# A change to a kernel

A Trainium2 kernel in raw Bass for eight cores. Each change is traced through the code before it is run; then its result is given, and at the end why.

## The inputs

From the reference program:

~~~python
kernel_name = 'mk_decoder_preln_d1_seqx_r8_8c12b9'
~~~

The reference program's inputs, by name, type and shape, before any split over the cores:

~~~text
x: float32 [8, 128, 512]
ctx_4096: float32 [8, 128, 512]
mask_BxSxS2_bk0: bool [8, 128, 128]
L0_attn_Wq: float32 [512, 512]
L0_attn_Wk: float32 [128, 512]
L0_attn_Wv: float32 [128, 512]
L0_attn_Wo: float32 [512, 512]
L0_xattn_position_bias: float32 [32, 128, 128]
L0_xattn_ln_weight: float32 [512]
L0_xattn_w_q: float32 [4096, 512]
L0_xattn_w_k: float32 [4096, 512]
L0_xattn_w_v: float32 [4096, 512]
L0_xattn_w_out: float32 [512, 4096]
L0_ffn_weight: float32 [512, 512]
L0_ffn_bias: float32 [512]
L0_ffn_lora_A: float32 [3, 16, 512]
L0_ffn_lora_B: float32 [3, 512, 16]
L0_ffn_lora_start_indices: int32 [4]
~~~

## The kernel

This version passes the check below.

~~~python
from contextlib import ExitStack
import concourse.bass as bass
from concourse import mybir
F32 = mybir.dt.float32
F32R = mybir.dt.float32r
U8 = mybir.dt.uint8
I32 = mybir.dt.int32
ALU = mybir.AluOpType
ACT = mybir.ActivationFunctionType
AX = mybir.AxisListType
CORES = 8
P = 128
D = 512
EC = D // P
EPS = 1e-5
MASKED = -1e30
SH, SKV, SD = 32, 8, 16
GR = SH // SKV
SPAD = 2 * SD
BLK = 2
TILES = SKV // BLK
STEPS = SKV
SSCALE = SD ** -0.5
XH, GH = 32, 4
GROUPS = XH // GH
WCOLS = EC * D
RANK = 48
LOW = 64
LROWS = LOW + RANK
PROJ = [(k, g) for g in range(GROUPS) for k in "KV"] + [("Q", g) for g in range(GROUPS)]
KQ = [p for p in PROJ if p[0] != "V"]
LOADS = [("SQ", 0), ("SKV", 0)] + PROJ[:2 * GROUPS - 4] + [("SO", 0)] + PROJ[2 * GROUPS - 4:2 * GROUPS + 4]
for _g in range(GROUPS):
    LOADS = LOADS + [("O", _g)] + [("Q", _g + 4)] * (_g + 4 < GROUPS)
SPLITS = [w for w in LOADS if w[0] in ("V", "O")]
SETS = 3
RING = 7
C_IDENT, C_CAUSAL, C_COSQ = 0, P, 2 * P
C_SINQ, C_COSK, C_SINK = C_COSQ + SD, C_COSQ + 2 * SD, C_COSQ + 3 * SD
NCONST = C_COSQ + 4 * SD
def build(nc, x, ctxt, loads, posbias, mask, lnw, ffn, ffn_bias, lora, starts, consts, out):
    with ExitStack() as ctx:
        def sb(name, shape, dt=F32, scope=ctx):
            return scope.enter_context(nc.sbuf_tensor(name, shape, dt))
        def sem(name):
            return ctx.enter_context(nc.semaphore(name))
        bank = [ctx.enter_context(nc.psum_tensor(f"bank{i}", [P, D], F32)) for i in range(8)]
        bP, bS, bT, bO, bJ, bW = bank[0:2], bank[2:4], bank[4], bank[5], bank[6], bank[7]
        bSS = [bank[2], bank[3], bank[6], bank[7]]
        bSUM = bank[3]
        bOT, bOUT, bL = bank[5], bank[6], bank[7]
        acc = sb("acc", [P, D])
        row = sb("row", [P, D])
        cst = sb("cst", [P, NCONST])
        ident, causal = cst[:, C_IDENT:C_IDENT + P], cst[:, C_CAUSAL:C_CAUSAL + P]
        cT = sb("cT", [P, D])
        cTH, cTL = sb("cTH", [P, D], F32R), sb("cTL", [P, D], F32R)
        ring = [sb(f"ring{i}", [P, WCOLS]) for i in range(RING)]
        WH = [sb(f"WH{i}", [P, WCOLS], F32R) for i in range(SETS)]
        WL = [sb(f"WL{i}", [P, WCOLS], F32R) for i in range(SETS)]
        xTH, xTL = sb("xTH", [P, D], F32R), sb("xTL", [P, D], F32R)
        xT = sb("xT", [P, D])
        KT = sb("KT", [P, XH * P])
        V = sb("V", [P, XH * P])
        qs = ExitStack()
        qpad, qT = sb("qpad", [P, SH * SPAD], scope=qs), sb("qT", [P, SH * SPAD], scope=qs)
        qs.close()
        ffn_w = sb("ffn_w", [P, WCOLS])
        wsum = sb("wsum", [P, D])[:]
        ps = ExitStack()
        sPT = [sb(f"sPT{i}", [P, D], scope=ps) for i in range(STEPS)]
        ps.close()
        pb = [sb(f"pb{i}", [P, GROUPS // 2 * D]) for i in range(2)]
        st6 = sb("st6", [P, 18])
        mv = sb("mv", [P, 6])
        veps, rstd = sb("veps", [P, 3]), sb("rstd", [P, 3])
        shift = sb("shift", [P, 1])
        rms, mhalf = sb("rms", [P, 1]), sb("mhalf", [P, 1])
        lnw_b, bias_b = sb("lnw_b", [P, D]), sb("bias_b", [P, D])
        mask8 = sb("mask8", [P, P], U8)
        madd, valid = sb("madd", [P, P]), sb("valid", [P, 1])
        lora_in = sb("lora_in", [LROWS, 2 * D + 2])
        la, lb, rowc = lora_in[:, 0:D], lora_in[:, D:2 * D], lora_in[:, 2 * D:2 * D + 2]
        lA, lBH, lBL = sb("lA", [LROWS, D], F32R), sb("lBH", [LROWS, D], F32R), sb("lBL", [LROWS, D], F32R)
        st_i, st_f = sb("st_i", [LROWS, 4], I32), sb("st_f", [LROWS, 4])
        cnt, coef = sb("cnt", [LROWS, 5]), sb("coef", [LROWS, 1])
        ones = madd
        sa = ExitStack()
        kpad, kT = sb("kpad", [P, SKV * SPAD], scope=sa), sb("kT", [P, SKV * SPAD], scope=sa)
        kr = [sb(f"kr{i}", [P, P], scope=sa) for i in range(2)]
        qr = [sb(f"qr{i}", [P, D], scope=sa) for i in range(2)]
        vpad = sb("vpad", [P, SKV * SPAD], scope=sa)
        sP = [sb(f"sP{i}", [P, D], scope=sa) for i in range(4)]
        smax = [sb(f"smax{i}", [P, 4], scope=sa) for i in range(4)]
        ssum, srec = sb("ssum", [P, SH], scope=sa), sb("srec", [P, SH], scope=sa)
        rx, rT, soT = (sb(n, [P, D], scope=sa) for n in ("rx", "rT", "soT"))
        sa.close()
        FH, FL = WH[len(SPLITS) % SETS], WL[len(SPLITS) % SETS]
        ca = ExitStack()
        QT = [sb(f"QT{i}", [P, D], scope=ca) for i in range(2)]
        cP = [sb(f"cP{i}", [P, D], scope=ca) for i in range(2)]
        PT = [sb(f"PT{i}", [P, D], scope=ca) for i in range(2)]
        OTH = [sb(f"OTH{i}", [P, D], F32R, ca) for i in range(2)]
        OTL = [sb(f"OTL{i}", [P, D], F32R, ca) for i in range(2)]
        cmax, csum, crec = ([sb(f"{n}{i}", [P, GH], scope=ca) for i in range(2)] for n in ("cmax", "csum", "crec"))
        ca.close()
        s_ring = [[sem(f"ring_loaded{i}_half{h}") for h in range(2)] for i in range(RING)]
        s_x, s_const, s_ctx, s_small, s_lora = (sem(n) for n in (
            "x_loaded", "consts_loaded", "ctx_loaded", "small_loaded", "lora_loaded"))
        s_lnw, s_bias, s_mask, s_ffn = (sem(n) for n in ("lnw_loaded", "bias_loaded", "mask_loaded", "ffn_loaded"))
        s_pb = [sem(f"posbias_loaded{i}") for i in range(2)]
        s_out = sem("out_stored")
        proj_done, kq_out, v_out = (sem(n) for n in ("projected", "kq_evacuated", "v_evacuated"))
        x_out = sem("x_evacuated")
        w_hi, w_lo_dve, w_lo_pool = sem("weights_high"), sem("weights_low_dve"), sem("weights_low_pool")
        ctx_hi, ctx_lo = sem("ctx_high"), sem("ctx_low")
        st_done, mv_done, ve_done, rstd_done = (sem(n) for n in ("stats", "moments", "var_eps", "rstd"))
        half_set, ms_step, rms_ready = sem("half_set"), sem("mean_square"), sem("rms_ready")
        xn_done, x_t = sem("x_normalised"), sem("x_transposed")
        hid, hadd = sem("hidden"), sem("hidden_added")
        p_sq, p_skv, q_part, q_rope, k_part, k_rope, v_self = (sem(n) for n in (
            "self_q", "self_kv", "q_part", "q_rope", "k_part", "k_rope", "self_v_evac"))
        pad_zero = sem("pads_zeroed")
        q_t, k_t, qt_dve, qt_act, kt_out = (sem(n) for n in (
            "q_transposed", "k_transposed", "qT_evac_dve", "qT_evac_act", "kT_evac"))
        s_s, s_add, s_max, s_exp, s_t, s_pt, s_pv = (sem(n) for n in (
            "s_scores", "s_masked", "s_max", "s_exp", "s_transposed", "s_pt_evac", "s_pv"))
        o_rec, o_rx, o_t, o_rt, o_norm, p_so, so_add = (sem(n) for n in (
            "o_recip", "o_recip_wide", "o_recip_transposed", "o_recip_evac", "o_norm", "self_out", "self_added"))
        valid_done, madd_done, bm_done = sem("valid_done"), sem("mask_add"), sem("bias_mask")
        c_s, c_add, c_max, c_exp, c_rec, c_rv, c_norm, c_t, c_pt, c_pv, c_ohi, c_olo, c_out = (sem(n) for n in (
            "c_scores", "c_added", "c_max", "c_exp", "c_recip", "c_recip_valid", "c_norm", "c_transposed", "c_pt_evac",
            "c_pv", "c_ohigh", "c_olow", "c_out"))
        co, co_done, l_zero, l_hi, l_lo, l_mm, weff_done = (sem(n) for n in (
            "coef", "lora_scaled", "lora_zeroed", "lora_high", "lora_low", "lora_mm", "weff_done"))
        bias_add, f_y, f_o = sem("bias_added"), sem("ffn_mm"), sem("ffn_sum")
        weff_hi, weff_lo = sem("weff_high"), sem("weff_low")
        out_hi, out_lo = sem("out_high"), sem("out_low")
        ones_set, w_sum, f_sum, shift_done, f_shift = (sem(n) for n in (
            "ones_set", "weff_summed", "ffn_column_sums", "shift", "ffn_shifted"))
        def at_least(eng, s, n):
            if n > 0:
                eng.wait_ge(s, n)
        def slot(w):
            i = LOADS.index(w)
            return ring[i % RING], s_ring[i % RING], 16 * (i // RING + 1)
        def blocks(ap, n=GH):
            return ap.rearrange("p (n t) -> p n t", n=n)
        def bcast(ap, n):
            return ap.unsqueeze(1).to_broadcast([P, n, ap.shape[1]])
        def parts(g):
            n = 2 if g == GROUPS - 1 else 1
            return [(g + i + 1, range(i * GH // n, (i + 1) * GH // n), (bT, bank[7])[i], (bank[2], bank[0])[i] if n > 1 else bOT)
                    for i in range(n)]
        def cols(heads):
            return slice(heads[0] * P, (heads[-1] + 1) * P)
        def wait_high(eng, w, h):
            eng.wait_ge(w_hi, 2 * SPLITS.index(w) + h + 1)
        def wait_low(eng, w, h):
            n = 2 * SPLITS.index(w) + h + 1
            eng.wait_ge(w_lo_dve, n)
            eng.wait_ge(w_lo_pool, n)
        def split_of(w):
            j = SPLITS.index(w)
            return WH[j % SETS], WL[j % SETS]
        def chunk(t, e, n=D):
            return t[:, e * n:(e + 1) * n]
        def width(kind):
            return 2 * SKV * SD if kind == "SKV" else D
        def low(eng, e_, w, e, done):
            j, n = SPLITS.index(w), width(w[0])
            r, _s, _n = slot(w)
            eng.wait_ge(w_hi, 2 * j + e // 2 + 1)
            e_.tensor_tensor(chunk(WL[j % SETS], e, n), chunk(r, e, n), chunk(WH[j % SETS], e, n).bitcast(F32), ALU.subtract)\
              .then_inc(done, 1)
        block = ctx.enter_context(nc.Block())
        @block.sync
        def _(sp):
            sp.dma_start(acc[:], x).then_inc(s_x, 16)
            sp.dma_start(cst[:], consts).then_inc(s_const, 16)
            for i, (kind, g) in enumerate(LOADS):
                if i >= RING:
                    w = LOADS[i - RING]
                    if w[0] in ("V", "O"):
                        wait_low(sp, w, 1)
                    elif w[0] in ("K", "Q"):
                        sp.wait_ge(proj_done, PROJ.index(w) + 1)
                    else:
                        sp.wait_ge({"SQ": p_sq, "SKV": p_skv, "SO": p_so}[w[0]], 1)
                r, s, _n = slot((kind, g))
                src = loads[kind]
                if kind in ("K", "V", "Q", "O"):
                    src = src[g]
                n = src.shape[1] // 2
                for h in range(2):
                    sp.dma_start(r[:, h * n:(h + 1) * n], src[:, h * n:(h + 1) * n]).then_inc(s[h], 16)
                if kind == "SKV":
                    sp.dma_start(cT[:], ctxt).then_inc(s_ctx, 16)
                if (kind, g) == ("K", 5):
                    sp.dma_start(lnw_b[:], lnw.partition_broadcast(P)).then_inc(s_lnw, 16)
                if kind == "SO":
                    sp.dma_start(mask8[:], mask).then_inc(s_mask, 16)
                if (kind, g) == ("Q", 0):
                    sp.wait_ge(s_pv, 1)
                    sp.dma_start(pb[0][:], posbias[0]).then_inc(s_pb[0], 16)
                if (kind, g) == ("Q", 2):
                    sp.dma_start(st_i[:], starts.partition_broadcast(LROWS)).then_inc(s_small, 16)
                    sp.dma_start(lora_in[:], lora).then_inc(s_lora, 16)
                if (kind, g) == ("O", 0):
                    sp.wait_ge(s_pv, 2)
                    sp.dma_start(pb[1][:], posbias[1]).then_inc(s_pb[1], 16)
                if (kind, g) == ("Q", 4):
                    sp.wait_ge(s_s, BLK)
                    sp.dma_start(ffn_w[:], ffn).then_inc(s_ffn, 16)
                if (kind, g) == ("Q", 6):
                    sp.dma_start(bias_b[:], ffn_bias.partition_broadcast(P)).then_inc(s_bias, 16)
            for i in range(2):
                c = slice(i * D // 2, (i + 1) * D // 2)
                sp.wait_ge(f_o, i + 1)
                sp.dma_start(out[:, c], acc[:, c]).then_inc(s_out, 16)
            sp.wait_ge(s_out, 2 * 16)
        @block.tensor
        def _(pe):
            mm = nc.tensor.matmul
            def transposes(src, dst, n, done):
                for e in range(n):
                    i = nc.tensor.transpose(dst[:, e * P:(e + 1) * P], src[:, e * P:(e + 1) * P], ident)
                i.then_inc(done, 1)
            def split_product(out_ap, w, done):
                H, L = split_of(w)
                pe.wait_ge(ctx_hi, 1)
                for e in range(EC):
                    if e % 2 == 0:
                        wait_high(pe, w, e // 2)
                    mm(out_ap, chunk(cTH, e, P), chunk(H, e), start=e == 0, stop=False)
                pe.wait_ge(ctx_lo, 1)
                for e in range(EC):
                    mm(out_ap, chunk(cTL, e, P), chunk(H, e), start=False, stop=False)
                for e in range(EC):
                    if e % 2 == 0:
                        wait_low(pe, w, e // 2)
                    i = mm(out_ap, chunk(cTH, e, P), chunk(L, e), start=False, stop=e == EC - 1)
                i.then_inc(done, 1)
            def plain_product(out_ap, w, lhsT, done):
                r, s, loaded = slot(w)
                n = width(w[0])
                for e in range(EC):
                    if e % 2 == 0:
                        pe.wait_ge(s[e // 2], loaded)
                    i = mm(out_ap, chunk(lhsT, e, P), chunk(r, e, n), start=e == 0, stop=e == EC - 1)
                i.then_inc(done, 1)
            def turned_product(out, w, rhs, done):
                r, s, loaded = slot(w)
                for e in range(EC):
                    if e % 2 == 0:
                        pe.wait_ge(s[e // 2], loaded)
                    for h in range(GH):
                        i = mm(chunk(out, h, P), chunk(r, e)[:, h * P:(h + 1) * P], chunk(rhs, e, P),
                               start=(e, h) == (0, 0), stop=(e, h) == (EC - 1, GH - 1))
                i.then_inc(done, 1)
            def project(kind, g):
                n = PROJ.index((kind, g))
                if n >= 2:
                    k, h = PROJ[n - 2]
                    if k == "V":
                        pe.wait_ge(v_out, h + 1)
                    else:
                        pe.wait_ge(kq_out, KQ.index((k, h)) + 1)
                if kind == "V":
                    split_product(bP[n % 2][:], (kind, g), proj_done)
                elif kind == "K":
                    pe.wait_ge(s_ctx, 16)
                    turned_product(bP[n % 2], (kind, g), cT, proj_done)
                else:
                    pe.wait_ge(x_out, 2)
                    turned_product(bP[n % 2], (kind, g), xT, proj_done)
            def lora_product(e):
                pe.wait_ge(l_hi, 2)
                pe.wait_ge(l_lo, 2)
                if e == 0:
                    pe.wait_ge(so_add, 1)
                at_least(pe, weff_done, e)
                mm(bL[:], chunk(lA, e, P), lBH[:], start=True, stop=False)
                mm(bL[:], chunk(lA, e, P), lBL[:], start=False, stop=True).then_inc(l_mm, 1)
            def self_turn():
                pe.wait_ge(q_rope, 1)
                for i in range(2):
                    transposes(qpad[:, i * D:(i + 1) * D], bS[i], 4, q_t)
                pe.wait_ge(k_rope, 1)
                transposes(kpad, bJ, BLK, k_t)
            def s_scores(b):
                if b == 0:
                    pe.wait_ge(qt_dve, 1)
                    pe.wait_ge(qt_act, 1)
                    pe.wait_ge(kt_out, 1)
                    pe.wait_ge(q_part, 3)
                else:
                    pe.wait_ge(s_add, TILES * b)
                for r in range(GR):
                    for j in range(TILES):
                        rows = slice(SPAD * j, SPAD * (j + 1))
                        i = mm(bSS[j][:, r * P:(r + 1) * P], chunk(qT, BLK * r + b, P)[rows], chunk(kT, b, P)[rows],
                               start=True, stop=True)
                i.then_inc(s_s, 1)
            def s_probs_t(G):
                pe.wait_ge(s_exp, G + 1)
                at_least(pe, s_pt, G)
                transposes(sP[G % 4], bT, 4, s_t)
            def s_values(b):
                pe.wait_ge(s_pt, TILES * (b + 1))
                if b == 0:
                    pe.wait_ge(v_self, BLK)
                    pe.wait_ge(k_part, 3)
                for j in range(TILES):
                    G = TILES * b + j
                    i = mm(bO[SPAD * j:SPAD * (j + 1), :], vpad[:, G * SPAD:(G + 1) * SPAD], sPT[G][:],
                           start=b == 0, stop=b == BLK - 1)
                i.then_inc(s_pv, 1)
            def self_turn_sums():
                pe.wait_ge(o_rx, 1)
                pe.wait_ge(s_add, STEPS)
                transposes(rx, bJ, GR, o_t)
            pe.wait_ge(s_const, 16)
            pe.wait_ge(xn_done, 1)
            transposes(row, bJ, EC, x_t)
            pe.wait_ge(x_out, 1)
            plain_product(bW[:], ("SQ", 0), xT, p_sq)
            plain_product(bO[:, 0:2 * P], ("SKV", 0), xT, p_skv)
            project("K", 0)
            self_turn()
            s_scores(0)
            project("V", 0)
            project("K", 1)
            s_probs_t(0)
            project("V", 1)
            s_probs_t(1)
            project("K", 2)
            s_scores(1)
            s_probs_t(2)
            project("V", 2)
            s_probs_t(3)
            s_values(0)
            project("K", 3)
            s_probs_t(4)
            project("V", 3)
            s_probs_t(5)
            project("K", 4)
            s_probs_t(6)
            project("V", 4)
            s_probs_t(7)
            project("K", 5)
            s_values(1)
            self_turn_sums()
            project("V", 5)
            pe.wait_ge(o_norm, 1)
            plain_product(bW[:], ("SO", 0), soT, p_so)
            project("K", 6)
            project("V", 6)
            pe.wait_ge(xn_done, 2)
            transposes(row, bJ, EC, x_t)
            project("K", 7)
            project("V", 7)
            project("Q", 0)
            project("Q", 1)
            def c_scores(g):
                pe.wait_ge(kq_out, GROUPS + g + 1)
                at_least(pe, c_add, g - 1)
                for h in range(GH):
                    c, k = slice(h * P, (h + 1) * P), slice((GH * g + h) * P, (GH * g + h + 1) * P)
                    i = mm(bS[g % 2][:, c], QT[g % 2][:, c], KT[:, k], start=True, stop=True)
                i.then_inc(c_s, 1)
            def c_probs_t(g):
                pe.wait_ge(c_norm, g + 1)
                if g == GROUPS - 1:
                    pe.wait_ge(weff_done, EC)
                at_least(pe, c_pt, g)
                for _n, heads, b, _v in parts(g):
                    for h in heads:
                        c = slice(h * P, (h + 1) * P)
                        i = nc.tensor.transpose(b[:, c], cP[g % 2][:, c], ident)
                    i.then_inc(c_t, 1)
            def c_values(g):
                if g == 0:
                    pe.wait_ge(v_out, GROUPS)
                    pe.wait_ge(o_norm, 1)
                if g < GROUPS - 1:
                    at_least(pe, c_olo, g)
                else:
                    pe.wait_ge(c_add, g)
                for n, heads, _t, b in parts(g):
                    pe.wait_ge(c_pt, n)
                    for h in heads:
                        c, k = slice(h * P, (h + 1) * P), slice((GH * g + h) * P, (GH * g + h + 1) * P)
                        i = mm(b[:, c], V[:, k], PT[g % 2][:, c], start=True, stop=True)
                    i.then_inc(c_pv, 1)
            def c_output(g, half):
                H, L = split_of(("O", g))
                heads = range(2 * half, 2 * half + 2)
                n = [n for n, part, *_b in parts(g) if heads[0] in part][0]
                pe.wait_ge(c_ohi, n)
                wait_high(pe, ("O", g), half)
                if (g, half) == (0, 0):
                    pe.wait_ge(x_out, 2)
                for h in heads:
                    mm(bOUT[:], chunk(OTH[g % 2], h, P), chunk(H, h), start=(g, h) == (0, 0), stop=False)
                pe.wait_ge(c_olo, n)
                for h in heads:
                    mm(bOUT[:], chunk(OTL[g % 2], h, P), chunk(H, h), start=False, stop=False)
                wait_low(pe, ("O", g), half)
                for h in heads:
                    i = mm(bOUT[:], chunk(OTH[g % 2], h, P), chunk(L, h), start=False,
                           stop=(g, h) == (GROUPS - 1, GH - 1))
                if half:
                    i.then_inc(c_out, 1)
            c_scores(0)
            for g in range(GROUPS - 2):
                project("Q", g + 2)
                if g:
                    c_probs_t(g - 1)
                c_scores(g + 1)
                if g >= 2:
                    c_output(g - 2, 0)
                if g:
                    c_values(g - 1)
                if g >= 2:
                    c_output(g - 2, 1)
                    lora_product(g - 2)
            last = GROUPS - 1
            c_probs_t(last - 2)
            c_scores(last)
            c_output(last - 3, 0)
            c_values(last - 2)
            c_output(last - 3, 1)
            c_probs_t(last - 1)
            c_output(last - 2, 0)
            c_values(last - 1)
            c_output(last - 2, 1)
            c_probs_t(last)
            c_output(last - 1, 0)
            c_values(last)
            c_output(last - 1, 1)
            c_output(last, 0)
            c_output(last, 1)
            for i, b in enumerate((bT, bank[7])):
                pe.wait_ge(xn_done, 3 + i)
                transposes(row[:, i * 2 * P:(i + 1) * 2 * P], b, 2, x_t)
            pe.wait_ge(ones_set, 1)
            pe.wait_ge(w_sum, EC - 1)
            pe.wait_ge(c_add, GROUPS)
            mm(bSUM[:], ones[:], wsum, start=True, stop=True).then_inc(f_sum, 1)
            for i in range(2):
                c = slice(i * D // 2, (i + 1) * D // 2)
                for e in range(EC):
                    if i == 0 and e % 2 == 0:
                        pe.wait_ge(out_hi, e // 2 + 1)
                        pe.wait_ge(weff_hi, e // 2 + 1)
                    mm(bP[i][:, c], chunk(xTH, e, P), chunk(FH, e)[:, c], start=e == 0, stop=False)
                for e in range(EC):
                    if i == 0 and e % 2 == 0:
                        pe.wait_ge(out_lo, e // 2 + 1)
                    mm(bP[i][:, c], chunk(xTL, e, P), chunk(FH, e)[:, c], start=False, stop=False)
                pe.wait_ge(weff_lo, EC)
                for e in range(EC):
                    y = mm(bP[i][:, c], chunk(xTH, e, P), chunk(FL, e)[:, c], start=False, stop=e == EC - 1)
                y.then_inc(f_y, 1)
        @block.scalar
        def _(act):
            def copy(dst, src):
                return nc.scalar.activation(dst, src, ACT.Copy)
            def high(kind, g=0):
                j, n = SPLITS.index((kind, g)), 2 * D
                r, s, loaded = slot((kind, g))
                if j >= SETS:
                    k, h = SPLITS[j - SETS]
                    if k == "O":
                        act.wait_ge(c_out, h + 1)
                    else:
                        act.wait_ge(proj_done, PROJ.index((k, h)) + 1)
                for i in range(2):
                    act.wait_ge(s[i], loaded)
                    copy(chunk(WH[j % SETS], i, n), chunk(r, i, n)).then_inc(w_hi, 1)
            def rows_out(n):
                act.wait_ge(x_t, n)
                copy(xT[:], bJ[:]).then_inc(x_out, 1)
            def turned_out(kind, g):
                n = PROJ.index((kind, g))
                act.wait_ge(proj_done, n + 1)
                if kind == "Q":
                    at_least(act, c_s, g - 1)
                dst = KT[:, g * D:(g + 1) * D] if kind == "K" else QT[g % 2][:]
                copy(dst, bP[n % 2][:]).then_inc(kq_out, 1)
            def s_exps(G):
                act.wait_ge(s_max, G + 1)
                for r in range(GR):
                    c, k = sP[G % 4][:, r * P:(r + 1) * P], SKV * r + BLK * (G % TILES) + G // TILES
                    i = nc.scalar.activation(c, c, ACT.Exp, bias=smax[G % 4][:, r:r + 1], accum_out=ssum[:, k:k + 1])
                i.then_inc(s_exp, 1)
            rows_out(1)
            act.wait_ge(s_ctx, 16)
            copy(cTH[:], cT[:]).then_inc(ctx_hi, 1)
            turned_out("K", 0)
            act.wait_ge(q_t, 2)
            copy(qT[:, D:2 * D], bS[1][:]).then_inc(qt_act, 1)
            act.wait_ge(k_t, 1)
            copy(kT[:], bJ[:, 0:SKV * SPAD]).then_inc(kt_out, 1)
            high("V", 0)
            s_exps(0)
            high("V", 1)
            s_exps(1)
            turned_out("K", 1)
            s_exps(2)
            high("V", 2)
            s_exps(3)
            turned_out("K", 2)
            s_exps(4)
            high("V", 3)
            s_exps(5)
            turned_out("K", 3)
            s_exps(6)
            high("V", 4)
            s_exps(7)
            turned_out("K", 4)
            high("V", 5)
            act.wait_ge(o_t, 1)
            copy(rT[:], bJ[:]).then_inc(o_rt, 1)
            turned_out("K", 5)
            high("V", 6)
            turned_out("K", 6)
            high("V", 7)
            rows_out(2)
            turned_out("K", 7)
            turned_out("Q", 0)
            turned_out("Q", 1)
            def c_exps(g):
                act.wait_ge(c_max, g + 1)
                for h in range(GH):
                    c = cP[g % 2][:, h * P:(h + 1) * P]
                    i = nc.scalar.activation(c, c, ACT.Exp, bias=cmax[g % 2][:, h:h + 1],
                                             accum_out=csum[g % 2][:, h:h + 1])
                i.then_inc(c_exp, 1)
            def c_out_hi(g):
                at_least(act, c_out, g - 1)
                for n, heads, _t, b in parts(g):
                    act.wait_ge(c_pv, n)
                    copy(OTH[g % 2][:, cols(heads)], b[:, cols(heads)]).then_inc(c_ohi, 1)
            highs = [(), (), (("O", 1),), (("O", 2),), (("O", 3), ("O", 4)), (("O", 5),)]
            for g in range(GROUPS - 2):
                c_exps(g)
                if g == 0:
                    act.wait_ge(s_lora, 16)
                    copy(lA[:], la).then_inc(l_hi, 1)
                    act.wait_ge(co_done, 1)
                    copy(lBH[:], lb).then_inc(l_hi, 1)
                if g == 1:
                    high("O", 0)
                turned_out("Q", g + 2)
                if g:
                    c_out_hi(g - 1)
                for w in highs[g]:
                    high(*w)
            c_exps(GROUPS - 2)
            high("O", 6)
            c_out_hi(GROUPS - 3)
            c_exps(GROUPS - 1)
            c_out_hi(GROUPS - 2)
            high("O", 7)
            c_out_hi(GROUPS - 1)
            act.wait_ge(weff_done, EC)
            act.wait_ge(c_out, GROUPS - 2)
            for i in range(2):
                c = slice(2 * i * D, 2 * (i + 1) * D)
                copy(FH[:, c], ffn_w[:, c]).then_inc(weff_hi, 1)
            for i, b in enumerate((bT, bank[7])):
                act.wait_ge(x_t, 3 + i)
                copy(xTH[:, 2 * i * P:2 * (i + 1) * P], b[:, 0:2 * P]).then_inc(out_hi, 1)
        @block.vector
        def _(dve):
            v = nc.vector
            def stats(k, src):
                v.bn_stats(st6[:, 6 * k:6 * k + 6], src[:]).then_inc(st_done, 1)
            def moments(k):
                dve.wait_ge(st_done, k + 1)
                v.bn_aggr(mv[:, 2 * k:2 * k + 2], st6[:, 6 * k:6 * k + 6]).then_inc(mv_done, 1)
                dve.wait_ge(mv_done, k + 1)
                v.tensor_scalar(veps[:, k:k + 1], mv[:, 2 * k + 1:2 * k + 2], EPS, None, ALU.add).then_inc(ve_done, 1)
            def normalise(k):
                dve.wait_ge(rstd_done, k + 1)
                return v.tensor_scalar(row[:], acc[:], mv[:, 2 * k:2 * k + 1], rstd[:, k:k + 1],
                                       ALU.subtract, ALU.mult)
            def values_out(g):
                dve.wait_ge(proj_done, PROJ.index(("V", g)) + 1)
                v.tensor_copy(V[:, g * D:(g + 1) * D], bP[1][:]).then_inc(v_out, 1)
            def lows(kind, g=0):
                for e in range(0, EC, 2):
                    low(dve, v, (kind, g), e, w_lo_dve)
            def s_mask_max(G):
                dve.wait_ge(s_s, G // TILES + 1)
                at_least(dve, s_t, G - 3)
                v.scalar_tensor_tensor(out=blocks(sP[G % 4][:]), in0=blocks(bSS[G % TILES][:]), scalar=SSCALE,
                                       in1=bcast(causal, GR), op0=ALU.mult, op1=ALU.add).then_inc(s_add, 1)
                dve.wait_ge(s_add, G + 1)
                v.tensor_reduce(smax[G % 4][:], blocks(sP[G % 4][:]), AX.X, ALU.max, negate=True).then_inc(s_max, 1)
            def s_probs_out(G):
                dve.wait_ge(s_t, G + 1)
                v.tensor_copy(sPT[G][:], bT[:]).then_inc(s_pt, 1)
            dve.wait_ge(s_x, 16)
            stats(0, acc)
            moments(0)
            normalise(0).then_inc(xn_done, 1)
            h2 = SD // 2
            cosq, sinq, cosk, sink = (cst[:, c:c + SD] for c in (C_COSQ, C_SINQ, C_COSK, C_SINK))
            def over(ap):
                return ap.unsqueeze(1).unsqueeze(1).to_broadcast([P, GR, SKV, ap.shape[1]])
            q = bW[:].rearrange("p (k r d) -> p r k d", k=SKV, r=GR)
            q0, q1 = (t[:].rearrange("p (r k d) -> p r k d", k=SKV, r=GR) for t in qr)
            dve.wait_ge(s_const, 16)
            dve.wait_ge(p_sq, 1)
            v.tensor_tensor(q0, q, over(cosq), ALU.mult).then_inc(q_part, 1)
            v.tensor_tensor(q1[:, :, :, 0:h2], q[:, :, :, h2:SD], over(sinq[:, 0:h2]), ALU.mult).then_inc(q_part, 1)
            v.tensor_tensor(q1[:, :, :, h2:SD], q[:, :, :, 0:h2], over(sinq[:, h2:SD]), ALU.mult).then_inc(q_part, 1)
            dve.wait_ge(q_part, 3)
            dve.wait_ge(pad_zero, 1)
            v.tensor_tensor(blocks(qpad[:], SH)[:, :, 0:SD], blocks(qr[0][:], SH), blocks(qr[1][:], SH), ALU.add)\
             .then_inc(q_rope, 1)
            k, k0, k1 = blocks(bO[:, 0:P], SKV), blocks(kr[0][:], SKV), blocks(kr[1][:], SKV)
            dve.wait_ge(p_skv, 1)
            v.tensor_tensor(k0, k, bcast(cosk, SKV), ALU.mult).then_inc(k_part, 1)
            v.tensor_tensor(k1[:, :, 0:h2], k[:, :, h2:SD], bcast(sink[:, 0:h2], SKV), ALU.mult).then_inc(k_part, 1)
            v.tensor_tensor(k1[:, :, h2:SD], k[:, :, 0:h2], bcast(sink[:, h2:SD], SKV), ALU.mult).then_inc(k_part, 1)
            dve.wait_ge(k_part, 3)
            dve.wait_ge(pad_zero, 2)
            v.tensor_tensor(blocks(kpad[:], SKV)[:, :, 0:SD], k0, k1, ALU.add).then_inc(k_rope, 1)
            dve.wait_ge(pad_zero, 3)
            for b in range(BLK):
                v.tensor_copy(blocks(vpad[:, b * P:(b + 1) * P], TILES)[:, :, b * SD:(b + 1) * SD],
                              blocks(bO[:, P + b * TILES * SD:P + (b + 1) * TILES * SD], TILES)).then_inc(v_self, 1)
            dve.wait_ge(ctx_hi, 1)
            v.tensor_tensor(cTL[:], cT[:], cTH[:].bitcast(F32), ALU.subtract).then_inc(ctx_lo, 1)
            dve.wait_ge(q_t, 1)
            v.tensor_copy(qT[:, 0:D], bS[0][:]).then_inc(qt_dve, 1)
            s_mask_max(0)
            lows("V", 0)
            s_mask_max(1)
            s_mask_max(2)
            s_mask_max(3)
            values_out(0)
            lows("V", 1)
            s_probs_out(0)
            values_out(1)
            s_probs_out(1)
            lows("V", 2)
            s_mask_max(4)
            s_probs_out(2)
            s_mask_max(5)
            values_out(2)
            s_probs_out(3)
            s_mask_max(6)
            lows("V", 3)
            s_probs_out(4)
            s_mask_max(7)
            values_out(3)
            s_probs_out(5)
            lows("V", 4)
            s_probs_out(6)
            values_out(4)
            s_probs_out(7)
            dve.wait_ge(s_exp, STEPS)
            v.reciprocal(srec[:], ssum[:]).then_inc(o_rec, 1)
            dve.wait_ge(o_rec, 1)
            v.tensor_copy(blocks(rx[:], SH), srec[:].unsqueeze(2).to_broadcast([P, SH, SD])).then_inc(o_rx, 1)
            lows("V", 5)
            dve.wait_ge(s_pv, BLK)
            dve.wait_ge(o_rt, 1)
            v.tensor_tensor(soT[:], bO[:], rT[:], ALU.mult).then_inc(o_norm, 1)
            values_out(5)
            dve.wait_ge(s_mask, 16)
            v.tensor_reduce(valid[:], mask8[:], AX.X, ALU.max).then_inc(valid_done, 1)
            v.tensor_scalar(madd[:], mask8[:], 1.0, -MASKED, ALU.subtract, ALU.mult).then_inc(madd_done, 1)
            lows("V", 6)
            dve.wait_ge(p_so, 1)
            v.tensor_tensor(acc[:], bW[:], acc[:], ALU.add).then_inc(so_add, 1)
            dve.wait_ge(so_add, 1)
            stats(1, acc)
            moments(1)
            normalise(1).then_inc(hid, 1)
            dve.wait_ge(hid, 1)
            v.tensor_tensor(acc[:], acc[:], row[:], ALU.add).then_inc(hadd, 1)
            dve.wait_ge(rms_ready, 1)
            dve.wait_ge(s_lnw, 16)
            dve.wait_ge(hadd, 1)
            v.scalar_tensor_tensor(out=row[:], in0=row[:], scalar=rms[:, 0:1], in1=lnw_b[:],
                                   op0=ALU.mult, op1=ALU.mult).then_inc(xn_done, 1)
            values_out(6)
            lows("V", 7)
            values_out(7)
            def lora_parts():
                dve.wait_ge(s_small, 16)
                dve.wait_ge(s_lora, 16)
                v.tensor_copy(st_f[:], st_i[:]).then_inc(co, 1)
                dve.wait_ge(co, 1)
                v.tensor_scalar(cnt[:, 0:4], st_f[:], rowc[:, 0:1], None, ALU.is_le).then_inc(co, 1)
                dve.wait_ge(co, 2)
                v.tensor_reduce(cnt[:, 4:5], cnt[:, 0:4], AX.X, ALU.add).then_inc(co, 1)
                dve.wait_ge(co, 3)
                v.tensor_scalar(coef[:], cnt[:, 4:5], rowc[:, 1:2], None, ALU.is_equal).then_inc(co, 1)
                dve.wait_ge(co, 4)
                v.tensor_scalar(lb, lb, coef[:, 0:1], None, ALU.mult).then_inc(co_done, 1)
                dve.wait_ge(l_hi, 1)
                v.tensor_tensor(lA[LOW:LROWS], la[LOW:LROWS], lA[LOW:LROWS].bitcast(F32), ALU.subtract).then_inc(l_lo, 1)
                dve.wait_ge(l_hi, 2)
                dve.wait_ge(l_zero, 1)
                v.tensor_tensor(lBL[0:RANK], lb[0:RANK], lBH[0:RANK].bitcast(F32), ALU.subtract).then_inc(l_lo, 1)
            def c_add_max(g):
                dve.wait_ge(c_s, g + 1)
                dve.wait_ge(bm_done, g + 1)
                at_least(dve, c_t, g - 1)
                v.tensor_tensor(cP[g % 2][:], bS[g % 2][:], chunk(pb[g // 4], g % 4), ALU.add).then_inc(c_add, 1)
                dve.wait_ge(c_add, g + 1)
                v.tensor_reduce(cmax[g % 2][:], blocks(cP[g % 2][:]), AX.X, ALU.max, negate=True).then_inc(c_max, 1)
            def c_reciprocal(g):
                dve.wait_ge(c_exp, g + 1)
                at_least(dve, c_norm, g - 1)
                v.reciprocal(crec[g % 2][:], csum[g % 2][:]).then_inc(c_rec, 1)
                dve.wait_ge(c_rec, g + 1)
                v.tensor_scalar(crec[g % 2][:], crec[g % 2][:], valid[:, 0:1], None, ALU.mult).then_inc(c_rv, 1)
            def c_out_lo(g):
                for n, heads, _t, b in parts(g):
                    c = cols(heads)
                    dve.wait_ge(c_ohi, n)
                    v.tensor_tensor(OTL[g % 2][:, c], b[:, c], OTH[g % 2][:, c].bitcast(F32), ALU.subtract)\
                     .then_inc(c_olo, 1)
            def c_probs_out(g):
                at_least(dve, c_pv, g - 1)
                for n, heads, b, _v in parts(g):
                    dve.wait_ge(c_t, n)
                    v.tensor_copy(PT[g % 2][:, cols(heads)], b[:, cols(heads)]).then_inc(c_pt, 1)
            dve.wait_ge(valid_done, 1)
            early = [(), (), (), (), (), (("O", 4),)]
            late = [(), (("O", 0),), (("O", 1),), (("O", 2),), (("O", 3),), (("O", 5),)]
            c_add_max(0)
            for g in range(GROUPS - 2):
                for w in early[g]:
                    lows(*w)
                if g:
                    c_probs_out(g - 1)
                c_reciprocal(g)
                c_add_max(g + 1)
                if g:
                    c_out_lo(g - 1)
                for w in late[g]:
                    lows(*w)
                if g == 0:
                    lora_parts()
                if g >= 2:
                    e = g - 2
                    dve.wait_ge(s_ffn, 16)
                    dve.wait_ge(l_mm, e + 1)
                    v.tensor_tensor(chunk(ffn_w, e), bL[:], chunk(ffn_w, e), ALU.add).then_inc(weff_done, 1)
            last = GROUPS - 1
            c_probs_out(last - 2)
            c_reciprocal(last - 1)
            c_add_max(last)
            c_out_lo(last - 2)
            c_probs_out(last - 1)
            c_reciprocal(last)
            lows("O", 6)
            c_out_lo(last - 1)
            c_probs_out(last)
            lows("O", 7)
            c_out_lo(last)
            for e in range(EC):
                dve.wait_ge(weff_hi, e // 2 + 1)
                v.tensor_tensor(chunk(FL, e), chunk(ffn_w, e), chunk(FH, e).bitcast(F32), ALU.subtract).then_inc(weff_lo, 1)
            dve.wait_ge(c_out, GROUPS)
            for i in range(2):
                c = slice(i * D // 2, (i + 1) * D // 2)
                v.tensor_tensor(row[:, c], bOUT[:, c], acc[:, c], ALU.add).then_inc(xn_done, 1)
            dve.wait_ge(xn_done, 4)
            stats(2, row)
            for i, b in enumerate((bT, bank[7])):
                c = slice(2 * i * P, 2 * (i + 1) * P)
                dve.wait_ge(out_hi, i + 1)
                v.tensor_tensor(xTL[:, c], b[:, 0:2 * P], xTH[:, c].bitcast(F32), ALU.subtract).then_inc(out_lo, 1)
            moments(2)
            dve.wait_ge(rstd_done, 3)
            v.tensor_scalar(shift[:], mv[:, 4:5], rstd[:, 2:3], -1.0, ALU.mult, ALU.mult).then_inc(shift_done, 1)
            dve.wait_ge(bias_add, 1)
            dve.wait_ge(f_sum, 1)
            dve.wait_ge(shift_done, 1)
            v.scalar_tensor_tensor(out=acc[:], in0=bSUM[:], scalar=shift[:, 0:1], in1=acc[:],
                                   op0=ALU.mult, op1=ALU.add).then_inc(f_shift, 1)
            dve.wait_ge(f_shift, 1)
            for i in range(2):
                c = slice(i * D // 2, (i + 1) * D // 2)
                dve.wait_ge(f_y, i + 1)
                v.scalar_tensor_tensor(out=acc[:, c], in0=bP[i][:, c], scalar=rstd[:, 2:3], in1=acc[:, c],
                                       op0=ALU.mult, op1=ALU.add).then_inc(f_o, 1)
        @block.gpsimd
        def _(pool):
            g_ = nc.gpsimd
            def rsqrt(k):
                pool.wait_ge(ve_done, k + 1)
                g_.tensor_tensor(rstd[:, k:k + 1], veps[:, k:k + 1], mhalf[:], ALU.pow).then_inc(rstd_done, 1)
            def rms_factor():
                pool.wait_ge(rstd_done, 2)
                g_.tensor_tensor(rms[:], rstd[:, 1:2], rstd[:, 1:2], ALU.mult).then_inc(ms_step, 1)
                pool.wait_ge(ms_step, 1)
                g_.tensor_tensor(rms[:], rms[:], mv[:, 3:4], ALU.mult).then_inc(ms_step, 1)
                pool.wait_ge(ms_step, 2)
                g_.tensor_scalar(rms[:], rms[:], EPS, None, ALU.add).then_inc(ms_step, 1)
                pool.wait_ge(ms_step, 3)
                g_.tensor_tensor(rms[:], rms[:], mhalf[:], ALU.pow).then_inc(rms_ready, 1)
            def lows(kind, g=0):
                for e in range(1, EC, 2):
                    low(pool, g_, (kind, g), e, w_lo_pool)
            def bias_mask(g):
                pool.wait_ge(madd_done, 1)
                pool.wait_ge(s_pb[g // 4], 16)
                c = blocks(chunk(pb[g // 4], g % 4))
                g_.tensor_tensor(c, c, bcast(madd[:], GH), ALU.add).then_inc(bm_done, 1)
            def c_normalise(g):
                pool.wait_ge(c_rv, g + 1)
                c = blocks(cP[g % 2][:])
                g_.tensor_tensor(c, c, crec[g % 2][:].unsqueeze(2).to_broadcast([P, GH, P]), ALU.mult)\
                  .then_inc(c_norm, 1)
            g_.memset(mhalf[:], -0.5).then_inc(half_set, 1)
            for t in (qpad, kpad, vpad):
                g_.memset(t[:], 0.0).then_inc(pad_zero, 1)
            pool.wait_ge(half_set, 1)
            rsqrt(0)
            g_.memset(lBL[:].bitcast(F32), 0.0).then_inc(l_zero, 1)
            for g in range(GROUPS - 1):
                lows("V", g)
            rsqrt(1)
            rms_factor()
            lows("V", GROUPS - 1)
            for g in range(GROUPS // 2):
                bias_mask(g)
            early = [(), (), (), (), (), (("O", 4),), (), ()]
            late = [(), (("O", 0),), (("O", 1),), (("O", 2),), (("O", 3),), (("O", 5),), (), (("O", 6), ("O", 7))]
            for g in range(GROUPS):
                for w in early[g]:
                    lows(*w)
                c_normalise(g)
                if GROUPS // 2 <= g + 2 < GROUPS:
                    bias_mask(g + 2)
                if g == GROUPS - 2:
                    pool.wait_ge(bm_done, GROUPS)
                    g_.memset(ones[:], 1.0).then_inc(ones_set, 1)
                for w in late[g]:
                    lows(*w)
                if EC < g + 1 < 2 * EC:
                    e = g + 1 - EC
                    pool.wait_ge(weff_done, e + 1)
                    at_least(pool, w_sum, e - 1)
                    g_.tensor_tensor(wsum, chunk(ffn_w, 0) if e == 1 else wsum, chunk(ffn_w, e), ALU.add).then_inc(w_sum, 1)
            pool.wait_ge(s_bias, 16)
            pool.wait_ge(xn_done, 4)
            g_.tensor_tensor(acc[:], row[:], bias_b[:], ALU.add).then_inc(bias_add, 1)
            rsqrt(2)
def rope_tables(n):
    import numpy as np
    f = np.float32
    inv = (f(1.0) / f(500000.0) ** (np.arange(0, SD, 2, dtype=f) / f(SD))).astype(f)
    wavelen = (f(2.0 * np.pi) / inv).astype(f)
    low, high = 1024 / 4.0, 1024 / 1.0
    scaled = np.where(wavelen > high, inv / f(32.0), inv).astype(f)
    smooth = ((f(1024) / wavelen - f(1.0)) / f(3.0)).astype(f)
    smoothed = ((f(1.0) - smooth) * scaled / f(32.0) + smooth * scaled).astype(f)
    medium = ~(wavelen < high) & ~(wavelen > low)
    scaled = np.where(medium, smoothed, scaled).astype(f)
    freqs = np.arange(n, dtype=f)[:, None] * scaled[None, :]
    emb = np.concatenate([freqs, freqs], axis=-1).astype(f)
    return np.cos(emb).astype(f), np.sin(emb).astype(f)
def shape_constants():
    import numpy as np
    c = np.zeros((P, NCONST), np.float32)
    cos, sin = rope_tables(P)
    rot = sin * np.where(np.arange(SD) < SD // 2, -1.0, 1.0).astype(np.float32)
    c[:, C_IDENT:C_IDENT + P] = np.eye(P)
    c[:, C_CAUSAL:C_CAUSAL + P] = np.where(np.tril(np.ones((P, P), bool)), 0.0, MASKED)
    for at, table in ((C_COSQ, cos), (C_SINQ, rot), (C_COSK, cos), (C_SINK, rot)):
        c[:, at:at + SD] = table
    return c
def kernel(**inputs):
    import numpy as np
    import concourse.bacc as bacc
    from concourse.bass_utils import run_bass_kernel_spmd as run
    a = {k: np.asarray(v) for k, v in inputs.items()}
    def on_partitions(wT):
        return wT.reshape(EC, P, -1).transpose(1, 0, 2).reshape(P, -1)
    def groups(w):
        return np.stack([on_partitions(w[g * D:(g + 1) * D].T) for g in range(GROUPS)])
    w_out = a["L0_xattn_w_out"].T.reshape(GROUPS, GH, P, D).transpose(0, 2, 1, 3).reshape(GROUPS, P, WCOLS)
    w_so = a["L0_attn_Wo"].T.reshape(BLK, TILES, GR, SD, D).transpose(1, 0, 3, 2, 4).reshape(P, WCOLS)
    kv = np.concatenate([a["L0_attn_Wk"].T, a["L0_attn_Wv"].T], axis=1)
    shared = {
        "wK": groups(a["L0_xattn_w_k"]), "wV": groups(a["L0_xattn_w_v"]), "wQ": groups(a["L0_xattn_w_q"]),
        "wO": w_out,
        "wSQ": on_partitions(a["L0_attn_Wq"].T), "wSKV": on_partitions(kv), "wSO": w_so,
        "posbias": a["L0_xattn_position_bias"].reshape(2, XH // 2, P, P).transpose(0, 2, 1, 3).reshape(2, P, -1),
        "lnw": a["L0_xattn_ln_weight"],
        "ffn": on_partitions(a["L0_ffn_weight"].T),
        "ffn_bias": a["L0_ffn_bias"],
        "starts": a["L0_ffn_lora_start_indices"],
        "consts": shape_constants(),
    }
    shared = {f"in_{k}": np.ascontiguousarray(w) for k, w in shared.items()}
    per_core = []
    for c in range(CORES):
        counts = np.stack([np.full(RANK, c), 2 + np.arange(RANK) // 16], axis=1).astype(np.float32)
        adapters = np.concatenate([a["L0_ffn_lora_A"].reshape(RANK, D),
                                   a["L0_ffn_lora_B"].transpose(0, 2, 1).reshape(RANK, D), counts], axis=1)
        between = np.zeros((LOW - RANK, adapters.shape[1]), np.float32)
        own = {"x": a["x"][c], "ctxt": on_partitions(a["ctx_4096"][c].T), "mask": a["mask_BxSxS2_bk0"][c],
               "lora": np.concatenate([adapters, between, adapters])}
        per_core.append({**shared, **{f"in_{k}": np.ascontiguousarray(w) for k, w in own.items()}})
    nc = bacc.Bacc("TRN2", target_bir_lowering=False, num_devices=1, dynamic_dma_scratch_size=1024)
    t = {k[3:]: nc.dram_tensor(k, w.shape, mybir.dt.from_np(w.dtype), kind="ExternalInput").ap()
         for k, w in per_core[0].items()}
    out = nc.dram_tensor("out", (P, D), F32, kind="ExternalOutput").ap()
    loads = {k[1:]: ap for k, ap in t.items() if k in ("wK", "wV", "wQ", "wO", "wSQ", "wSKV", "wSO")}
    build(nc, t["x"], t["ctxt"], loads, t["posbias"], t["mask"], t["lnw"], t["ffn"], t["ffn_bias"], t["lora"],
          t["starts"], t["consts"], out)
    r = run(nc, per_core, core_ids=list(range(CORES)))
    return np.stack([r.results[c]["out"] for c in range(CORES)])
~~~

## The check

Each version is built for the chip and then run in the instruction-level simulator with its race detector on. The run must end, and the outputs must be finite and agree with the reference within bounds. A version can fail by a data race, a semaphore race, a deadlock, NaN or inf, wrong values, a read of memory that it has not written, or a refusal by the build. The simulator fills memory that was never written with NaN and refuses most reads of bytes that still belong to an earlier tile. The race detector takes semaphore waits and drains, with what follows from them, as order. Queue order serves between TensorE's matmuls and transposes, except in the row-tile case below; on another engine it does not order a compute instruction's write after an earlier compute instruction's read, whatever the distance. It also counts as data races, when nothing orders them, two engines on one PSUM bank and 32-partition quadrant, reads included; two matmuls from different row tiles of one tiling mode into one bank and quadrant; and two Pool instructions in which different Q7 cores both read or both write the same 16 partitions, the cores being counted from each operand's start partition. A wait on an engine's compute instruction covers its earlier compute instructions. Most reads of SBUF or PSUM bytes last written under another tensor's name are refused, padding included.

## Change 1, to the kernel above

~~~diff
--- before.py
+++ after.py
@@ -58,7 +58,6 @@
         ring = [sb(f"ring{i}", [P, WCOLS]) for i in range(RING)]
         WH = [sb(f"WH{i}", [P, WCOLS], F32R) for i in range(SETS)]
         WL = [sb(f"WL{i}", [P, WCOLS], F32R) for i in range(SETS)]
-        xTH, xTL = sb("xTH", [P, D], F32R), sb("xTL", [P, D], F32R)
         xT = sb("xT", [P, D])
         KT = sb("KT", [P, XH * P])
         V = sb("V", [P, XH * P])
@@ -95,7 +94,6 @@
         ssum, srec = sb("ssum", [P, SH], scope=sa), sb("srec", [P, SH], scope=sa)
         rx, rT, soT = (sb(n, [P, D], scope=sa) for n in ("rx", "rT", "soT"))
         sa.close()
-        FH, FL = WH[len(SPLITS) % SETS], WL[len(SPLITS) % SETS]
         ca = ExitStack()
         QT = [sb(f"QT{i}", [P, D], scope=ca) for i in range(2)]
         cP = [sb(f"cP{i}", [P, D], scope=ca) for i in range(2)]
@@ -134,8 +132,7 @@
         co, co_done, l_zero, l_hi, l_lo, l_mm, weff_done = (sem(n) for n in (
             "coef", "lora_scaled", "lora_zeroed", "lora_high", "lora_low", "lora_mm", "weff_done"))
         bias_add, f_y, f_o = sem("bias_added"), sem("ffn_mm"), sem("ffn_sum")
-        weff_hi, weff_lo = sem("weff_high"), sem("weff_low")
-        out_hi, out_lo = sem("out_high"), sem("out_low")
+        out_evac = sem("out_evacuated")
         ones_set, w_sum, f_sum, shift_done, f_shift = (sem(n) for n in (
             "ones_set", "weff_summed", "ffn_column_sums", "shift", "ffn_shifted"))
         def at_least(eng, s, n):
@@ -452,16 +449,8 @@
                 c = slice(i * D // 2, (i + 1) * D // 2)
                 for e in range(EC):
                     if i == 0 and e % 2 == 0:
-                        pe.wait_ge(out_hi, e // 2 + 1)
-                        pe.wait_ge(weff_hi, e // 2 + 1)
-                    mm(bP[i][:, c], chunk(xTH, e, P), chunk(FH, e)[:, c], start=e == 0, stop=False)
-                for e in range(EC):
-                    if i == 0 and e % 2 == 0:
-                        pe.wait_ge(out_lo, e // 2 + 1)
-                    mm(bP[i][:, c], chunk(xTL, e, P), chunk(FH, e)[:, c], start=False, stop=False)
-                pe.wait_ge(weff_lo, EC)
-                for e in range(EC):
-                    y = mm(bP[i][:, c], chunk(xTH, e, P), chunk(FL, e)[:, c], start=False, stop=e == EC - 1)
+                        pe.wait_ge(out_evac, e // 2 + 1)
+                    y = mm(bP[i][:, c], chunk(xT, e, P), chunk(ffn_w, e)[:, c], start=e == 0, stop=e == EC - 1)
                 y.then_inc(f_y, 1)
         @block.scalar
         def _(act):
@@ -565,14 +554,9 @@
             c_out_hi(GROUPS - 2)
             high("O", 7)
             c_out_hi(GROUPS - 1)
-            act.wait_ge(weff_done, EC)
-            act.wait_ge(c_out, GROUPS - 2)
-            for i in range(2):
-                c = slice(2 * i * D, 2 * (i + 1) * D)
-                copy(FH[:, c], ffn_w[:, c]).then_inc(weff_hi, 1)
             for i, b in enumerate((bT, bank[7])):
                 act.wait_ge(x_t, 3 + i)
-                copy(xTH[:, 2 * i * P:2 * (i + 1) * P], b[:, 0:2 * P]).then_inc(out_hi, 1)
+                copy(xT[:, 2 * i * P:2 * (i + 1) * P], b[:, 0:2 * P]).then_inc(out_evac, 1)
         @block.vector
         def _(dve):
             v = nc.vector
@@ -768,19 +752,12 @@
             c_probs_out(last)
             lows("O", 7)
             c_out_lo(last)
-            for e in range(EC):
-                dve.wait_ge(weff_hi, e // 2 + 1)
-                v.tensor_tensor(chunk(FL, e), chunk(ffn_w, e), chunk(FH, e).bitcast(F32), ALU.subtract).then_inc(weff_lo, 1)
-            dve.wait_ge(c_out, GROUPS)
             for i in range(2):
                 c = slice(i * D // 2, (i + 1) * D // 2)
+                dve.wait_ge(c_out, GROUPS)
                 v.tensor_tensor(row[:, c], bOUT[:, c], acc[:, c], ALU.add).then_inc(xn_done, 1)
             dve.wait_ge(xn_done, 4)
             stats(2, row)
-            for i, b in enumerate((bT, bank[7])):
-                c = slice(2 * i * P, 2 * (i + 1) * P)
-                dve.wait_ge(out_hi, i + 1)
-                v.tensor_tensor(xTL[:, c], b[:, 0:2 * P], xTH[:, c].bitcast(F32), ALU.subtract).then_inc(out_lo, 1)
             moments(2)
             dve.wait_ge(rstd_done, 3)
             v.tensor_scalar(shift[:], mv[:, 4:5], rstd[:, 2:3], -1.0, ALU.mult, ALU.mult).then_inc(shift_done, 1)
~~~

### Trace

**Step 1. The diff, hunk by hunk.**
- Allocations: `xTH, xTL` (two [128, 512] F32R tensors, 2048 bytes per partition each) go.
- `FH, FL`, the aliases of `WH[16 % 3]` and `WL[16 % 3]` (set 1), go.
- Semaphores: `weff_hi, weff_lo, out_hi, out_lo` go and `out_evac` comes.
- PE: the twelve split matmuls per half become four, `chunk(xT, e, P)` against `chunk(ffn_w, e)[:, c]`, into `bP[i][:, c]` (banks 0 and 1), waiting on `out_evac`.
- ACT: the two `FH` copies go with the waits `weff_done >= EC` and `c_out >= GROUPS - 2`. The copies out of bT and bank 7 now write `xT` and increment `out_evac`.
- DVE: the four `FL` subtractions go with the `weff_hi` waits, and the two `xTL` subtractions go with the `out_hi` waits. `c_out >= GROUPS` moves inside the loop.

**Step 2. Leftover names.** `FH`, `FL`, `xTH`, `xTL`, `weff_hi`, `weff_lo`, `out_hi` and `out_lo` occurred in the definitions, the final PE loop, the end of the ACT stream and the end of the DVE stream. All those lines are in the diff. Pool and SP use none of them. No NameError results.

**Step 3. Space and overlays.** The total shrinks by 4096 bytes per partition. The removed pair was allocated outside every nested stack, so the scoped tensors keep their relative positions. `qpad` and `qT` are 4096 bytes each, and `ffn_w` (8192 bytes) takes exactly that place after `qs.close()`. The `sa` and `ca` groups start together as before. No new overlap appears.

**Step 4. Operands of the new matmul.** `xT` and `ffn_w` are both F32, so no F32R is mixed with F32. `chunk(xT, e, P)` is [128, 128]. `chunk(ffn_w, e)` is columns 512e to 512e+511, cut by `c` to 256 columns; for e=3, i=1 the absolute columns are 1792 to 2047, inside 2048. The output is 256 fp32 columns, half a bank. The Trainium skill's PSUM page limits one matmul output to one 2 KiB bank, which this respects. The same kind of matmul, plain F32, is used by `plain_product`.

**Step 5. Is `ffn_w` finished when PE reads it?** PE formerly read `FH`, guarded by `weff_hi`; now it reads `ffn_w` itself. Writers are the DMA (`s_ffn`) and DVE's `v.tensor_tensor(chunk(ffn_w, e), bL[:], chunk(ffn_w, e), ALU.add).then_inc(weff_done, 1)`.
- That runs for g = 2, 3, 4, 5, so e = 0..3 and `weff_done` reaches 4. Each follows `dve.wait_ge(s_ffn, 16)`.
- On PE, `c_probs_t(last)` has `if g == GROUPS - 1: pe.wait_ge(weff_done, EC)`, a wait for 4, well before the final loop.

The removed ACT wait is therefore not the only one. DMA, then DVE, then PE is a closed chain. Pool's `wsum` additions only read `ffn_w`, so two readers share it harmlessly. The bytes were last written under the name `ffn_w`, over the old `qpad`/`qT` bytes.

**Step 6. Reuse of `xT`.** Does ACT overwrite `xT` while a projection still reads it? The last reader is `project("Q", 7)`, index 23 in `PROJ`, issued in the g=5 trip of the PE loop. ACT waits `x_t >= 3`, incremented by the PE transposes after `c_output(last, 1)`. That wait covers PE's earlier instructions, including all reads of `xT`. The earlier ACT write, `rows_out(2)`, is ordered too: PE waited `x_out >= 2` before projecting Q, then raised `x_t` to 3.

**Step 7. Counts of `x_t` and `out_evac`.** `x_t` is raised once by each of the two full transposes, then to 3 and 4 at the end. ACT copies bT columns 0..255 to `xT` columns 0..255 and raises `out_evac` to 1; bank 7 goes to columns 256..511 and raises it to 2.
- PE, i=0, e=0: waits 1 and reads chunks 0 and 1.
- e=2: waits 2 and reads chunks 2 and 3.
- i=1: needs no further wait.

Only ACT increments, and the skill's PSUM page calls the ScalarE queue strict FIFO. PE's two waits name the successive values. Every byte of `xT` it reads is freshly written.

**Step 8. Banks 0 and 1.** `out_lo` used to put PE after DVE's late work. Does anything still hold bank 0? `parts(7)` gives (8, heads 0-1, bT, bank 2) and (9, heads 2-3, bank 7, bank 0). Bank 0 is read by `c_out_hi(7)` and `c_out_lo(7)`. `c_output(7, 1)` waits `c_ohi >= 9` and `c_olo >= 9`; the totals are 7 + 2 = 9. Both readers have finished before the final matmuls. Bank 1 last held Q7 (23 % 2 = 1); `c_scores(7)` waits `kq_out >= 16`, its evacuation. V results in `bP[1]` were covered by `v_out`.

At the end DVE reads bank 0 after `f_y >= 1` while PE writes bank 1: separate banks. `start` falls on e=0 alone in each bank.

**Step 9. bT, bank 7 and bank 3.** Transposes write bT and bank 7 after `c_pt` 8 and 9 were awaited in `c_values(7)`, so DVE's reads are over. `weff_done >= 4` covers the `bL` reads of bank 7. ACT is now the only reader there, one reader fewer than before. `bSUM` in bank 3 keeps `c_add >= GROUPS`, and its product keeps `ones_set` and `w_sum >= 3`.

**Step 10. DVE after the removals.** In the first trip `c_out >= 8` still precedes the `bOUT` read; the second wait is redundant. The `row` overwrite against the earlier PE transposes of `row` is covered by that same `c_out`. `stats(2, row)` keeps `xn_done >= 4`, `moments(2)` keeps `st_done`/`mv_done`, and `shift` waits `rstd_done >= 3`. Before the `acc` update come `bias_add`, `f_sum` and `shift_done`. The removed subtractions supplied no order that these need.

**Step 11. Progress and numbers.** PE reaches `c_out` 8, DVE raises `xn_done` to 3 and 4, PE transposes, ACT evacuates, PE multiplies. Pool meanwhile needs `xn_done` 4, then `ve_done` 3, both from DVE without any PE result beyond `c_out`. There is no cycle. The mathematics is the same product, row times W_eff, in plain fp32 rather than a three-term split, so precision does not suffer; the later rstd scaling and mean shift are untouched.

**Step 12. Weighing.** No fault was found. The riskiest new access is PE's direct read of `ffn_w` after its `weff_hi` guard vanished; `pe.wait_ge(weff_done, EC)` in `c_probs_t(last)` closes it. Second is the reuse of `xT`, closed by `act.wait_ge(x_t, 3 + i)`. The forecast is that the version passes.

Verdict before the run: it passes the check (chance of passing: 95 in 100).

### Result

The version passed the check. It also gave the right result on a Trainium2 chip.

## Why change 1 passed

A near version failed with a data race:

~~~text
PsumBankConflict: PSUM bank conflict (core 0): DVE READ(bank6) and the earlier PE WRITE(bank6) both use PSUM bank 6, partitions 0-31, and nothing orders them: the earlier instruction is PE instruction #662 and engine DVE is only synchronized with PE instructions through #658.
Prior Instruction I-1158 :  PE Matmult out=[dt.float32@bank6_set+256:[[512, 128], [1, 256]]] in=[dt.float32r@WH0_set+1792:[[2048, 128], [1, 256]], dt.float32r@OTL1_set+384:[[512, 128], [1, 128]]] start_tensor_calc=False stop_tensor_calc=False tile_size=(128, 128) tile_position=(0, 0) 
[cut]
~~~

From that version to this one:

~~~diff
--- before.py
+++ after.py
@@ -399,19 +399,15 @@
                 if (g, half) == (0, 0):
                     pe.wait_ge(x_out, 2)
-                end = (g, half) == (GROUPS - 1, 1)
-                n_cols = D // 2 if end else D
-                for at in range(0, D, n_cols):
-                    c = slice(at, at + n_cols)
-                    for h in heads:
-                        mm(bOUT[:, c], chunk(OTH[g % 2], h, P), chunk(H, h)[:, c], start=(g, h) == (0, 0), stop=False)
-                    pe.wait_ge(c_olo, n)
-                    for h in heads:
-                        mm(bOUT[:, c], chunk(OTL[g % 2], h, P), chunk(H, h)[:, c], start=False, stop=False)
-                    wait_low(pe, ("O", g), half)
-                    for h in heads:
-                        i = mm(bOUT[:, c], chunk(OTH[g % 2], h, P), chunk(L, h)[:, c], start=False,
-                               stop=end and at > 0 and h == GH - 1)
-                    if half:
-                        i.then_inc(c_out, 1)
+                for h in heads:
+                    mm(bOUT[:], chunk(OTH[g % 2], h, P), chunk(H, h), start=(g, h) == (0, 0), stop=False)
+                pe.wait_ge(c_olo, n)
+                for h in heads:
+                    mm(bOUT[:], chunk(OTL[g % 2], h, P), chunk(H, h), start=False, stop=False)
+                wait_low(pe, ("O", g), half)
+                for h in heads:
+                    i = mm(bOUT[:], chunk(OTH[g % 2], h, P), chunk(L, h), start=False,
+                           stop=(g, h) == (GROUPS - 1, GH - 1))
+                if half:
+                    i.then_inc(c_out, 1)
             c_scores(0)
             for g in range(GROUPS - 2):
@@ -759,5 +755,5 @@
             for i in range(2):
                 c = slice(i * D // 2, (i + 1) * D // 2)
-                dve.wait_ge(c_out, GROUPS + i)
+                dve.wait_ge(c_out, GROUPS)
                 v.tensor_tensor(row[:, c], bOUT[:, c], acc[:, c], ALU.add).then_inc(xn_done, 1)
             dve.wait_ge(xn_done, 4)
~~~

The easiest break was bank 6, at the seam between PE's output sum and DVE's `row`. `c_output` puts `i.then_inc(c_out, 1)` only under `if half:`, once per group, on the last `L` matmul. So count 8 comes with the last write of `bOUT` in group 7, and `dve.wait_ge(c_out, GROUPS)` holds both half reads behind it.

The near version cut that final output into two column halves and raised `c_out` after each. DVE waited `GROUPS + i`, so its first half read could start at 8 while PE still wrote columns 256 to 511. The message names that write: `bank6_set+256`, from `WH0_set+1792` (chunk 3, column 256) and `OTL1_set+384` (head 3). DVE was synchronized only through #658, likely the increment for the first half; the named write is #662. Disjoint columns do not help: the check's rule, and the Trainium skill's PSUM page, count bank and 32-partition quadrant.

The dropped split also leaves `ffn_w` and `xT` read directly. `pe.wait_ge(weff_done, EC)` in `c_probs_t(last)` and the `out_evac` waits order these reads.

The trace in hindsight. The forecast was right. Step 5 decided it for the new read of `ffn_w`, with steps 6 and 7 for `xT`. Step 10 placed `c_out >= 8` before the `bOUT` read, a count that in the near version came before the last writes to the bank. It did not spell out that the eighth increment sits on the last matmul into bank 6, but the code bears it out. The result settles the remaining doubts about the plain F32 product's accuracy and the removed waits, in the simulator and, for the values, on the chip.

To carry over. When a matmul output is handed over in column halves, check that the reader waits for the last write to the whole PSUM bank and quadrant. When a split copy is dropped, find another wait that orders the direct read of its source.
